# A change to a kernel

A Trainium2 kernel in raw Bass. Each change is traced through the code before it is run; then its result is given, and at the end why.

## The inputs

From the reference program:

~~~python
kernel_name = 'mk_vit_tower_cls_d1_tok_img1024_r4_bb9454'
~~~

The reference program's inputs, by name, type and shape:

~~~text
x: float32 [32, 3, 256, 256]
cls_tok: float32 [1, 1, 256]
L0_tok_scharr: float32 [2, 1, 3, 3]
L0_attn_w_qkv: float32 [256, 768]
L0_attn_b_qkv: float32 [768]
L0_attn_w_out: float32 [256, 256]
L0_attn_b_out: float32 [256]
L0_ffn_clip_x: float32 [1]
L0_ffn_clip_down: float32 [1]
L0_ffn_w_gate: float32 [704, 256]
L0_ffn_w_up: float32 [704, 256]
L0_ffn_w_down: float32 [256, 704]
~~~

## The kernel

This version passes the check below. Parts that the changes do not touch are left out, as marked.

~~~python
import concourse.bass as bass
from concourse import mybir
from contextlib import ExitStack
import numpy as np
B, CH, IMG, D = 32, 3, 256, 256
T = IMG + 1
H, HD = 16, 16
I = 704
P = 128
# ... lines 10 to 23 stand in the diff
EPS = 1e-5
NEG = -1e30
QMAX = 127.0
MAGIC = 1.5 * 2.0 ** 23
IT = (I + P - 1) // P
# ... lines 29 to 42 stand in the diff
                c[GK * dx + r + dy, C_BAND + GR * dy + r] = 1.0
    return c
def vit_tower(nc, x, cls_tok, scharr, w_qkv, b_qkv, w_out, b_out, clip_x, clip_down,
              w_gate, w_up, w_down, table, out):
# ... lines 47 to 54 stand in the diff
    with ctx:
        def sb(name, shape, dt=fp32):
            return ctx.enter_context(nc.sbuf_tensor(name, shape, dt))
        def sem(name):
            return ctx.enter_context(nc.semaphore(name))
        h2 = sb("h2", [P, B * QT, D])
        stat2 = sb("stat2", [P, 2, B * QT])
        colmax = sb("colmax", [P, B * QT + 1])
        tab = sb("tab", [P, C_END])
        ident = tab[:, C_ID:C_ID + P]
        half = sb("half", [P, QT])
        one = sb("one", [P, P])
# ... lines 67 to 84 stand in the diff
        clip = sb("clip", [P, 2])
        attention = ctx.enter_context(ExitStack())
# ... lines 87 to 99 stand in the diff
        ccol = sb("ccol", [P, KC])
        cstat = sb("cstat", [1, 6 + 2])
        gray = sb("gray", [P, QT, IMG])
        gst = sb("gst", [3 * GK, GB, IMG])
        habs = sb("habs", [P, QT, 2, IMG])
        st1 = sb("st1", [P, QT, 6])
        ag1 = sb("ag1", [P, QT, 2])
        ve1 = sb("ve1", [P, QT])
        rs1 = sb("rs1", [P, QT])
        st2 = sb("st2", [P, QT, 6])
        ag2 = sb("ag2", [P, QT, 2])
        ve2 = sb("ve2", [P, QT])
        rs2 = sb("rs2", [P, QT])
        xhat = sb("xhat", [P, QT, D])
        x2 = sb("x2", [P, QT, D])
# ... lines 115 to 126 stand in the diff
        den = sb("den", [P, 4 * 4 * IMG // P])
        def pb(name, shape):
            return attention.enter_context(nc.psum_tensor(name, shape, fp32))
        ST = [pb(f"ST{i}", [P, 2, 512]) for i in range(2)]
        SX = [pb(f"SX{i}", [P, 512]) for i in range(2)]
        G = pb("G", [P, 2, 512])
        s_const = sem("s_const")
        s_wo = sem("s_wo")
# ... lines 135 to 141 stand in the diff
        x_loaded = [sem(f"x_loaded{i}") for i in range(2)]
        gray_step = sem("gray_step")
        gray_saved = sem("gray_saved")
# ... lines 145 to 149 left out
        xhat_done = sem("xhat_done")
        xT_done = sem("xT_done")
        xT_ready = sem("xT_ready")
# ... lines 153 to 172 stand in the diff
        rec_done, rec_saved = sem("rec_done"), sem("rec_saved")
        rden_loaded = sem("rden_loaded")
        yn_done = sem("yn_done")
# ... lines 176 to 182 left out
        def wait(eng, s, b, per, k):
            if isinstance(b, int):
                if 0 <= b < B:
                    eng.wait_ge(s, b * per + k)
            else:
                eng.wait_ge(s, b * per + k)
        def valid(b):
            return not isinstance(b, int) or 0 <= b < B
# ... lines 191 to 200 left out
        def rows2(b):
            return slice(2 * b, 2 * b + 2) if isinstance(b, int) else bass.ds(b * 2, 2)
        w_loaded = sem("w_loaded")
        w_step = sem("w_step")
        w_pe, w_copied = sem("w_pe"), sem("w_copied")
        TW = [(w, k) for w in range(2) for k in range(IT)] + [(2, k) for k in range(KC)]
        def w_ready(w, k):
# ... lines 208 to 214 stand in the diff
            def const(dst, src, slow=False):
                sp.dma_start(dst, src, allow_slow_non_contiguous=slow).then_inc(s_const, 16)
            const(tab[:, :], table)
            const(wqkv[:, :, :], w_qkv.rearrange("(c p) n -> p c n", p=P))
            const(wo[:, :, :], w_out.rearrange("(c p) n -> p c n", p=P))
            const(bqk[:, :], b_qkv.rearrange("(c p) -> p c", p=P), slow=True)
            const(bv_row[:, :], b_qkv[2 * D:3 * D].rearrange("(o n) -> o n", o=1).broadcast_to([P, D]))
            for dx in range(3):
                for f in range(2):
                    const(taps[GK * dx:GK * dx + GK, f, :],
                          scharr[f, 0, :, dx].rearrange("(o n) -> o n", o=1).broadcast_to([GK, 3]), slow=True)
            const(crow[:, 0, :], cls_tok[0, :, :])
            const(crow[:, 2, :], b_out.rearrange("(o n) -> o n", o=1))
# ... lines 228 to 234 stand in the diff
            sp.dma_start(gray_dram[IMG + 1:IMG + 2, 0:IMG], zero[0:1, :]).then_inc(s_zero, 16)
            sp.dma_start(gray_dram[0:1, IMG:IMG + 2], zero[0:1, 0:2]).then_inc(s_zero, 16)
            sp.dma_start(gray_dram[IMG + 1:IMG + 2, IMG:IMG + 2], zero[0:1, 0:2]).then_inc(s_zero, 16)
            for col in (0, IMG + 1):
                for t in range(QT):
# ... lines 240 to 243 left out
            def load_x(b, par):
                src = xv[b] if isinstance(b, int) else xv[bass.ds(b, 1)].rearrange("o p c t w -> (o p) c t w")
# ... lines 246 to 248 left out
            def load_weights():
                sp.wait_ge(gray_step, 2 * B)
                for src, dst in ((w_gate, wraw[0]), (w_up, wraw[1])):
# ... lines 252 to 272 stand in the diff
                        sp.dma_start(den_dram[j:j + 1], yun[32 * j + HD:32 * j + HD + 1, :, :]
                                     ).then_inc(den_saved, 16)
                    wait(sp, rec_saved, bO - 1, 16, 16)
                    wait(sp, den_saved, bO, 64, 64)
                    sp.dma_start(den[:, :], spread(den_dram)).then_inc(den_loaded, 16)
                if valid(bO):
                    wait(sp, rec_done, bO, 1, 1)
                    sp.dma_start(spread(rec_dram), den[:, :]).then_inc(rec_saved, 16)
                    wait(sp, out_done, bO - 1, 1, 1)
                    wait(sp, rec_saved, bO, 16, 16)
# ... lines 283 to 301 stand in the diff
                    for t in range(QT):
                        sp.dma_start(gray_dram[1 + P * t:1 + P * t + P, 1:1 + IMG],
# ... lines 304 to 306 left out
                    for dx in range(3):
                        src = bass.AP(gray_dram.tensor, dx,
                                      [[IMG + 2, GK], [GR * (IMG + 2), GB], [1, IMG]])
# ... lines 310 to 314 left out
        def _(pool):
            count = [0]
            def fill(dst, value):
                nc.gpsimd.memset(dst, value).then_inc(s_init, 1)
                count[0] += 1
# ... lines 320 to 325 stand in the diff
            for i in range(2):
# ... lines 327 to 350 stand in the diff
                    src = lambda c: xin[par][:, c, :, :]
                    nc.gpsimd.tensor_tensor(gray[:, :, :], src(0), src(1), ALU.add).then_inc(gray_step, 1)
                    wait(pool, gray_step, n, 2, 1)
                    nc.gpsimd.tensor_tensor(gray[:, :, :], gray[:, :, :], src(2), ALU.add).then_inc(gray_step, 1)
                if valid(bC):
                    wait(pool, ln1, bC, LN, LN)
                    wait(pool, xhat_done, bC - 1, 2, 2)
                    nc.gpsimd.tensor_tensor(rs1[:, :], ve1[:, :], half[:, :], ALU.pow).then_inc(rs1_done, 1)
                if valid(bO):
# ... lines 360 to 396 stand in the diff
                    for t in range(QT):
                        nc.scalar.activation(habs[:, t, :, :], ST[0][:, t, :].rearrange("p (f w) -> p f w", f=2),
                                             ACT.Abs, scale=0.5).then_inc(abs_done, 1)
                if valid(n):
                    if isinstance(n, int):
                        act.wait_ge(x_loaded[par], 48 * (n // 2 + 1))
                    else:
# ... lines 404 to 414 stand in the diff
                        wait(act, v_done, bP, 1, 1)
                        nc.scalar.copy(xT[:, :, 1:T], SX[0][:, :].rearrange("p (c t) -> p c t", c=KC)
                                       ).then_inc(xT_ready, 1)
                if valid(bA):
                    for hp in range(H // 2):
                        g = hp // 2
                        wait(act, sT_done, bA, 8, hp + 1)
                        if hp % 2 == 0:
                            if g >= 2:
# ... lines 424 to 431 stand in the diff
                            wait(act, pv_done, bA, 4, 2)
                            wait(act, yn_done, bA - 1, 1, 1)
                            nc.scalar.copy(yun[:, 0:2, :], G[:, 0, :].rearrange("p (g t) -> p g t", g=2)
                                           ).then_inc(yun_ready, 1)
                    wait(act, pv_done, bA, 4, 4)
                    nc.scalar.copy(yun[:, 2:4, :], G[:, 1, :].rearrange("p (g t) -> p g t", g=2)
                                   ).then_inc(yun_ready, 1)
# ... lines 439 to 446 stand in the diff
                if w < 2:
                    dst = (wgT, wuT)[w][:, :, P * k:P * k + IW[k]]
                    nc.scalar.activation(dst, src[:, 0:2 * P].rearrange("p (c i) -> p c i", c=KC)[:, :, 0:IW[k]],
                                         ACT.Copy, bias=-MAGIC).then_inc(w_copied, 1)
                else:
                    src = ST[i % 2]
                    nc.scalar.activation(wdT[:, 0:4, P * k:P * k + P],
                                         src[:, 0, :].rearrange("p (i o) -> p i o", o=P), ACT.Copy, bias=-MAGIC)
                    nc.scalar.activation(wdT[:, 4, P * k:P * k + P], src[:, 1, 0:P], ACT.Copy, bias=-MAGIC)
                    nc.scalar.activation(wdT[0:IW[-1], 5, P * k:P * k + P], src[0:IW[-1], 1, P:2 * P],
                                         ACT.Copy, bias=-MAGIC).then_inc(w_copied, 1)
        @block.vector
        def _(dve):
# ... lines 460 to 471 stand in the diff
                    else:
                        nc.vector.scalar_tensor_tensor(cw[:, f, :], band, taps[:, f, dy:dy + 1], cw[:, f, :],
                                                       ALU.mult, ALU.add).then_inc(s_prep, 1)
# ... lines 475 to 478 left out
            nc.vector.tensor_scalar(cstat[:, 7:8], cstat[:, 7:8], EPS, None, ALU.add).then_inc(s_cst, 1)
            dve.wait_ge(s_crs, 1)
            nc.vector.tensor_scalar(crow[:, 1, :], crow[:, 0, :], cstat[:, 6:7], cstat[:, 7:8],
                                    ALU.subtract, ALU.mult).then_inc(s_cst, 1)
            dve.wait_ge(s_cpe, 1)
            nc.vector.tensor_copy(xT[:, :, 0], G[:, 0, 0:KC]).then_inc(s_cst, 1)
            dve.wait_ge(s_cpe, 2)
            nc.vector.tensor_tensor(ccol[:, :], G[:, 0, 4:4 + KC], bqk[:, 2 * KC:3 * KC], ALU.add).then_inc(s_cst, 1)
            dve.wait_ge(s_cpe, 3)
            nc.vector.tensor_tensor(crow[:, 3, :], G[0:1, 1, 0:D], crow[:, 2, :], ALU.add).then_inc(s_cst, 1)
            dve.wait_ge(s_cst, 7)
            nc.vector.tensor_tensor(crow[:, 3, :], crow[:, 3, :], crow[:, 0, :], ALU.add).then_inc(s_cst, 1)
            dve.wait_ge(s_cst, 8)
            nc.vector.bn_stats(cstat[:, 0:6], crow[:, 3, :]).then_inc(s_cst, 1)
            dve.wait_ge(s_cst, 9)
            nc.vector.bn_aggr(cstat[:, 6:8], cstat[:, 0:6]).then_inc(s_cst, 4)
# ... lines 495 to 504 stand in the diff
                for t in range(QT):
                    nc.vector.bn_stats(st[:, t, :], rows[:, t, :]).then_inc(s, 1)
                wait(dve, s, b, LN, 3)
                nc.vector.tensor_scalar(h2[:, rows2(b), :], rows[:, :, :], 1.0, None, ALU.mult)
                for t in range(QT):
# ... lines 510 to 512 left out
                nc.vector.tensor_scalar(ve[:, :], ag[:, :, 1], EPS, None, ALU.add).then_inc(s, 2)
# ... lines 514 to 538 left out
            def step(n, par):
                bC, bP, bA, bO = n - 1, n - 2, n - 3, n - 4
# ... lines 541 to 545 left out
                if valid(bO):
                    wait(dve, den_loaded, bO, 16, 16)
                    nc.vector.reciprocal(den[:, :], den[:, :]).then_inc(rec_done, 1)
                maxima(bA, range(6, 16))
                if isinstance(n, int) and n == FIN:
                    quantise(2)
                if valid(bO):
                    wait(dve, rden_loaded, bO, 64, 64)
# ... lines 554 to 564 stand in the diff
                    for k in range(KT):
                        nc.vector.tensor_tensor(
                            vaug[par][0:KEYS[k], k, :, 0:HD],
                            ST[1][0:KEYS[k], k // 2, D * (k % 2):D * (k % 2) + D].rearrange("p (h d) -> p h d", d=HD),
                            bv_row[0:KEYS[k], :].rearrange("p (h d) -> p h d", d=HD), ALU.add).then_inc(v_ready, 1)
                if valid(bC):
                    wait(dve, abs_done, bC, 2, 2)
                    wait(dve, xhat_done, bC - 1, 2, 2)
                    nc.vector.tensor_tensor(edge[:, :, :], habs[:, :, 0, :], habs[:, :, 1, :], ALU.add
                                            ).then_inc(ln1, 1)
                    stats(bC, edge, ln1, st1, ag1, ve1, lambda: wait(dve, rs1_done, bC - 1, 1, 1))
                if valid(bO):
                    wait(dve, out_done, bO, 1, 1)
# ... lines 578 to 580 left out
                if valid(bC):
                    wait(dve, rs1_done, bC, 1, 1)
                    wait(dve, xT_done, bC - 1, 1, 1)
                    for t in range(QT):
                        nc.vector.tensor_scalar(xhat[:, t, :], edge[:, t, :], ag1[:, t, 0:1], rs1[:, t:t + 1],
                                                ALU.subtract, ALU.mult).then_inc(xhat_done, 1)
                if valid(bO):
                    stats(bO, resid, ln2, st2, ag2, ve2, lambda: wait(dve, rs2_done, bO - 1, 1, 1))
                    wait(dve, rs2_done, bO, 1, 1)
                    for t in range(QT):
                        nc.vector.tensor_scalar(x2[:, t, :], resid[:, t, :], ag2[:, t, 0:1], rs2[:, t:t + 1],
                                                ALU.subtract, ALU.mult).then_inc(x2_step, 1)
                    wait(dve, x2_step, bO, XS, 2)
                    nc.vector.tensor_reduce(colmax[:, rows2(bO)], x2[:, :, :], AX.X, ALU.max,
                                            apply_absolute_value=True)
                    nc.vector.tensor_copy(stat2[:, 0, rows2(bO)], ag2[:, :, 0])
                    nc.vector.tensor_copy(stat2[:, 1, rows2(bO)], rs2[:, :]).then_inc(x2_step, 2)
            pipeline(dve, step)
        @block.tensor
        def _(pe):
            mm = nc.tensor.matmul
# ... lines 602 to 608 stand in the diff
            last.then_inc(s_cpe, 1)
            pe.wait_ge(s_cst, 5)
            for m in range(KC):
                for c in range(KC):
                    last = mm(G[:, 0, 4 + m:5 + m], wqkv[:, c, 2 * D + P * m:2 * D + P * m + P], xT[:, c, 0:1],
                              start=c == 0, stop=c == KC - 1)
            last.then_inc(s_cpe, 1)
            pe.wait_ge(s_cst, 6)
            for m in range(KC):
# ... lines 618 to 659 stand in the diff
                    w, k = TW[i]
                    pe.wait_ge(w_step, w_ready(w, k))
                    if i >= 2:
                        pe.wait_ge(w_copied, i - 1)
                    if w < 2:
                        for c in range(KC):
                            last = nc.tensor.transpose(ST[i % 2][:, 0, P * c:P * c + IW[k]],
                                                       wraw[w][0:IW[k], k, P * c:P * c + P], ident[0:IW[k], 0:IW[k]])
# ... lines 668 to 672 left out
            def step(n, par):
                bC, bP, bA, bO = n - 1, n - 2, n - 3, n - 4
                odd = 1 - par
                def keys():
                    if valid(bP):
                        wait(pe, xT_ready, bP, 1, 1)
                        wait(pe, exp_done, bO, 8, 8)
# ... lines 680 to 684 left out
                def queries(m):
                    if valid(bP):
                        if m == 0:
                            wait(pe, yun_ready, bO, 2, 2)
# ... lines 689 to 693 left out
                def values(ks):
                    if valid(bP):
                        if ks[0] == 0:
                            wait(pe, kx_ready, bP, 4, 4)
# ... lines 698 to 704 left out
                def edges(t):
                    if valid(bC):
                        if t == 0:
                            wait(pe, gst_loaded, bC, 48, 48)
                            wait(pe, exp_done, bO, 8, 8)
                        for f in range(2):
                            for j in range(4):
                                last = mm(ST[0][32 * j:32 * j + 32, t, IMG * f:IMG * f + IMG], cw[:, f, :],
                                          gst[:, 4 * t + j, :], start=True, stop=True)
# ... lines 714 to 742 stand in the diff
                    pe.wait_ge(exp_done, 8 * B)
                    turn(range(0, 2 * IT))
                if valid(bO):
                    wait(pe, yn_done, bO, 1, 1)
                    wait(pe, max_done, bA, H, H)
                    for t in range(QT):
# ... lines 749 to 752 left out
                def transposes():
                    if valid(bC):
                        wait(pe, xhat_done, bC, 2, 2)
                        wait(pe, max_done, bA, H, H)
                        for c in range(KC):
                            for t in range(QT):
                                last = nc.tensor.transpose(SX[0][:, IMG * c + P * t:IMG * c + P * t + P],
# ... lines 760 to 766 stand in the diff
                    wait(pe, qx_ready, bP, 4, 4)
                    for hp in range(H // 2):
                        if hp >= 2:
                            wait(pe, exp_done, bA, 8, hp - 1)
                        scores_t(bA, odd, hp)
                        if hp >= 3 and hp % 2 == 1:
                            outputs(bA, odd, hp // 2 - 1)
# ... lines 774 to 781 left out
        def sb(name, shape, dt=fp32):
            return ctx.enter_context(nc.sbuf_tensor(name, shape, dt))
        h_dram = nc.dram_tensor("h_dram", [NB, P, IT, TB], fp32, kind="Internal").ap()
        TT = TB // P
# ... lines 786 to 851 left out
        def _(sp):
# ... lines 853 to 870 left out
            def load(n, par):
# ... lines 872 to 874 left out
                if on(m):
                    b = at2(m)
                    waitb(sp, oy_ready, m, 1, 1)
                    for i in range(2):
# ... lines 879 to 881 left out
                        sp.dma_start(dst[1:T].rearrange("(t p) d -> p t d", p=P),
                                     oy[par][:, QT * i:QT * i + QT, :]).then_inc(o_saved[par], 16)
# ... lines 884 to 890 left out
        def _(pool):
            pool.wait_ge(c_step, 5)
            nc.gpsimd.tensor_tensor(cst2[:, 7:8], cst2[:, 7:8], half[0:NC, 0:1], ALU.pow).then_inc(c_pool, 1)
# ... lines 894 to 897 left out
            def add(n, par):
                if on(n - 2):
# ... lines 900 to 902 left out
                    rows = slice(b * TT * D, (b + 1) * TT * D) if isinstance(b, int) else \
                        bass.ds(b * (TT * D), TT * D)
                    nc.gpsimd.tensor_tensor(o, o, h2f[:, rows], ALU.add).then_inc(oy_ready, 1)
            pipe2(pool, add)
        @block.scalar
        def _(act):
            nc.scalar.activation(sg[:, :], clip[:, :], ACT.Exp, scale=-1.0).then_inc(sig_act, 1)
            act.wait_ge(c_pe, 3)
            nc.scalar.activation(xqTc[:, :, :], XP[:, 0, 0:KC * NC].rearrange("p (c t) -> p c t", c=KC),
                                 ACT.Copy, bias=-MAGIC).then_inc(c_act, 1)
# ... lines 913 to 917 left out
            def first(n, par):
                bT, bG = n - 1, n - 2
                if on(n):
# ... lines 921 to 923 left out
                    for t in range(TT):
                        i = tile_of(n, t, 1)
                        nc.scalar.activation(xn[par][:, t, :], h2f[:, tile_of(n, t, D)], ACT.Identity,
                                             bias=nbias[:, i], scale=stat2[:, 1, i]).then_inc(xnorm, 1)
                if on(bG):
                    for k in range(IT):
# ... lines 930 to 934 left out
                        nc.scalar.activation(silu[0:IW[k], k % 2, :], GU[k % 3][0:IW[k], 0, :], ACT.Silu,
                                             scale=gsc[0:IW[k], k:k + 1]).then_inc(silu_done, 1)
# ... lines 937 to 946 left out
            def second(n, par):
                m = n - 1
                if on(m):
# ... lines 950 to 953 left out
                    nc.scalar.activation(hq[1 - par][0:IW[-1], IT - 1, :], h[0:IW[-1], IT - 1, :],
                                         ACT.Copy, bias=-MAGIC).then_inc(hq_ready, 1)
            pipe2(act, second)
        @block.vector
        def _(dve):
# ... lines 959 to 974 left out
            nc.vector.tensor_copy(sd_row[:, :], GU[2][:, 1, 0:D]).then_inc(sd_copied, 1)
# ... lines 976 to 1004 left out
            def first(n, par):
                b = n - 2
                if on(b):
                    h = h_of(b, par)
                    for k in range(IT):
# ... lines 1010 to 1015 left out
                        nc.vector.tensor_tensor(h[0:IW[k], k, :], silu[0:IW[k], k % 2, :],
                                                GU[k % 3][0:IW[k], 1, :], ALU.mult).then_inc(prod_done, 1)
                if on(n):
                    waitb(dve, xnorm, n, TT, TT)
                    nc.vector.tensor_scalar(xn[par][:, :, :], xn[par][:, :, :], ainv[:, 0:1], MAGIC,
                                            ALU.mult, ALU.add).then_inc(xquant, 1)
# ... lines 1022 to 1024 left out
                if on(b):
                    waitb(dve, prod_done, b, IT, IT)
                    at = slice(b, b + 1) if isinstance(b, int) else bass.ds(b, 1)
# ... lines 1028 to 1056 left out
            def second(n, par):
# ... lines 1058 to 1073 left out
                if on(m):
# ... lines 1075 to 1078 left out
                    for i in range(2):
                        waitb(dve, down_done, m, 2, i + 1)
                        nc.vector.tensor_tensor(oy[par][:, 2 * i:2 * i + 2, :],
                                                GU[i][:, par, :].rearrange("p (t d) -> p t d", t=2),
                                                sd_row2[:, :, :], ALU.mult).then_inc(oscaled, 1)
# ... lines 1084 to 1086 left out
        def _(pe):
            mm = nc.tensor.matmul
            mm(GU[2][0:NC, 0, 0:D], one[0:1, 0:NC], crow[0:1, 3, :], start=True, stop=True).then_inc(c_pe, 1)
# ... lines 1090 to 1143 left out
def kernel(x, cls_tok, L0_tok_scharr, L0_attn_w_qkv, L0_attn_b_qkv, L0_attn_w_out, L0_attn_b_out,
# ... lines 1145 to 1147 left out
    given = dict(x=x, cls_tok=cls_tok, scharr=L0_tok_scharr, w_qkv=L0_attn_w_qkv, b_qkv=L0_attn_b_qkv,
                 w_out=L0_attn_w_out, b_out=L0_attn_b_out, clip_x=L0_ffn_clip_x, clip_down=L0_ffn_clip_down,
# ... lines 1150 to 1157 left out
~~~

## The check

Each version is built for the chip and then run in the instruction-level simulator with its race detector on. The run must end, and the outputs must be finite and agree with the reference within bounds. A version can fail by a data race, a semaphore race, a deadlock, NaN or inf, wrong values, a read of memory that it has not written, or a refusal by the build. The simulator fills memory that was never written with NaN and refuses most reads of bytes that still belong to an earlier tile.

## Change 1, to the kernel above

~~~diff
--- before.py
+++ after.py
@@ -10,14 +10,15 @@
 QT = IMG // P
 KC = D // P
 KT = 3
-KW = (T + KT - 1) // KT
+KW = P
 KEYS = [min(KW, T - KW * k) for k in range(KT)]
 Q0 = [0] + [KW * k - 1 for k in range(1, KT)]
 QN = [IMG - q for q in Q0]
 QAT = [sum(QN[:k]) for k in range(KT)]
-MW = KW - 1
-Q_SLOT, K_SLOT = (0, 1, 2, 0, 1, 0), (0, 0, 0, 1, 1, 2)
-SR = len(Q_SLOT) * HD
+QEND = QAT[-1] + QN[-1]
+NQ = 4
+S0, S1 = T, 0
+SD = S0 + 1 - (S1 + P + 1)
 GB, GR = 8, IMG // 8
 GK = GR + 2
 GRAY = (0.2989, 0.587, 0.114)
@@ -29,14 +30,18 @@
 IW = [min(P, I - P * k) for k in range(IT)]
 TB = 512
 NB = B * IMG // TB
-C_ID, C_MS, C_MT, C_BAND = 0, P, P + P + 1, P + P + 1 + KW
-C_END = C_BAND + 3 * GR
+C_ID, C_MS, C_BAND = 0, P, 2 * P
+C_HALF = C_BAND + 3 * GR
+C_ROW = C_HALF + 2
+C_END = C_ROW + 2
 def shape_constants():
     c = np.zeros((P, C_END), np.float32)
     p = np.arange(P)[:, None]
     c[:, C_ID:C_ID + P] = p == np.arange(P)
-    c[:, C_MS:C_MS + P + 1] = np.where(np.arange(P + 1) > p + 1, NEG, 0.0)
-    c[:, C_MT:C_MT + KW] = np.where(p > np.arange(KW), NEG, 0.0)
+    c[:, C_MS:C_MS + P] = np.where(np.arange(P) > p, NEG, 0.0)
+    for e in range(2):
+        c[:, C_HALF + e] = (p[:, 0] // HD) % 2 == e
+        c[:, C_ROW + e] = p[:, 0] % (2 * HD) == HD * (1 - e)
     for dy in range(3):
         for dx in range(3):
             for r in range(GR):
@@ -47,8 +52,6 @@
     fp32, bf16 = mybir.dt.float32, mybir.dt.bfloat16
     ALU, ACT, AX = mybir.AluOpType, mybir.ActivationFunctionType, mybir.AxisListType
     gray_dram = nc.dram_tensor("gray_dram", [IMG + 2, IMG + 2], fp32, kind="Internal").ap()
-    q_dram = nc.dram_tensor("q_dram", [2, 3, D, IMG], bf16, kind="Internal").ap()
-    k_dram = nc.dram_tensor("k_dram", [2, 3, D, T], bf16, kind="Internal").ap()
     den_dram = nc.dram_tensor("den_dram", [4, 4, IMG], fp32, kind="Internal").ap()
     rec_dram = nc.dram_tensor("rec_dram", [4, 4, IMG], fp32, kind="Internal").ap()
     ctx = ExitStack()
@@ -67,18 +70,9 @@
         crow = sb("crow", [1, 4, D])
         wraw = [sb("wg_raw", [P, IT, D]), sb("wu_raw", [P, IT, D])]
         xin = [w.rearrange("p (c t) w -> p c t w", c=CH) for w in wraw]
-        kqr = sb("kqr", [P, 3 * KC * T])
-        kx, kr = [kqr[:, KC * T * i:KC * T * (i + 1)].rearrange("p (c t) -> p c t", c=KC) for i in range(2)]
-        qx = kqr[:, 2 * KC * T:2 * KC * T + KC * IMG].rearrange("p (c t) -> p c t", c=KC)
-        wraw.append(kqr[:, 0:KC * I].rearrange("p (k i) -> p k i", k=KC))
-        kpart_ = sb("kpart", [P, 3 * KC * T], bf16)
-        qpart_ = sb("qpart", [P, 3 * KC * IMG], bf16)
-        kpart = kpart_[:, :].rearrange("p (s c t) -> p s c t", s=3, c=KC)
-        qpart = qpart_[:, :].rearrange("p (s c t) -> p s c t", s=3, c=KC)
-        wgT, wuT = [w[:, 0:KC * I].rearrange("p (c i) -> p c i", c=KC) for w in (kpart_, qpart_)]
-        qst_ = sb("qst0", [P, H, IMG], bf16)
-        qst = [qst_[0:SR + 2, :, :]]
-        wdT = qst_[:, 0:IT, :]
+        wraw.append(sb("wd_raw", [P, KC, I]))
+        wgT, wuT = [sb(name, [P, KC, I], bf16) for name in ("wgT", "wuT")]
+        wdT = sb("wdT", [P, IT, D], bf16)
         wsc = [sb("wg_sc", [P, IT]), sb("wu_sc", [P, IT]), sb("wd_sc", [P, KC])]
         winv = [sb("wg_inv", [P, IT]), sb("wu_inv", [P, IT]), sb("wd_inv", [P, KC])]
         sdiag = sb("sdiag", [P, KC, P])
@@ -87,13 +81,14 @@
         def sb(name, shape, dt=fp32):
             return attention.enter_context(nc.sbuf_tensor(name, shape, dt))
         ident_b = sb("ident_b", [P, P], bf16)
-        mask_s = sb("mask_s", [P, P + 1], bf16)
-        mask_t = sb("mask_t", [P, KW], bf16)
+        mask_s = sb("mask_s", [P, QT, P], bf16)
         wqkv = sb("wqkv", [P, KC, 3 * D])
         wo_pad = sb("wo_pad", [P, 4, D])
         wo = sb("wo", [P, KC, D])
         bqk = sb("bqk", [P, 6])
-        bq4 = sb("bq4", [P, KC])
+        qs = sb("qs", [P, 2])
+        qb = sb("qb", [P, KC, 2])
+        kb = sb("kb", [P, KC, 2])
         bv_row = sb("bv_row", [P, D])
         taps = sb("taps", [3 * GK, 2, 3])
         cw = sb("cw", [3 * GK, 2, GR])
@@ -115,12 +110,10 @@
         edge = sb("edge", [P, QT, D])
         resid = sb("resid", [P, QT, D])
         xT = sb("xT", [P, KC, T])
-        qr = sb("qr", [P, KC, IMG])
-        kst = [sb(f"kst{i}", [SR + 2, H, T + 1], bf16) for i in range(2)]
-        qst.append(sb("qst1", [SR + 2, H, IMG], bf16))
+        kx = [sb(f"kx{i}", [P, NQ, T]) for i in range(2)]
+        qx = [sb(f"qx{i}", [P, NQ, IMG]) for i in range(2)]
         vaug = [sb(f"vaug{i}", [P, KT, H, 32]) for i in range(2)]
-        mneg = sb("mneg", [P, QT, H])
-        mpart = sb("mpart", [H, 2, IMG], bf16)
+        mneg = sb("mneg", [P, QT, NQ, P])
         prob = sb("prob", [P, 2, 4, 512])
         yun = sb("yun", [P, 4, IMG])
         yn = sb("yn", [P, 4, IMG])
@@ -135,7 +128,6 @@
         s_zero = sem("s_zero")
         s_init = sem("s_init")
         s_prep = sem("s_prep")
-        s_bq4 = sem("s_bq4")
         s_cst = sem("s_cst")
         s_crs = sem("s_crs")
         s_cpe = sem("s_cpe")
@@ -153,20 +145,14 @@
         k_done, q_done, v_done = sem("k_done"), sem("q_done"), sem("v_done")
         kx_ready, qx_ready = sem("kx_ready"), sem("qx_ready")
         v_ready = sem("v_ready")
-        k_rest, q_rest = sem("k_rest"), sem("q_rest")
-        k_mid, q_mid = sem("k_mid"), sem("q_mid")
-        k_low, q_low = sem("k_low"), sem("q_low")
         gray_scaled = sem("gray_scaled")
-        k_saved, q_saved = sem("k_saved"), sem("q_saved")
-        kst_loaded = [sem(f"kst_loaded{i}") for i in range(2)]
-        qst_loaded = [sem(f"qst_loaded{i}") for i in range(2)]
         s_done = sem("s_done")
         max_done = sem("max_done")
         mT_done = sem("mT_done")
-        msplit = sem("msplit")
-        m_loaded = sem("m_loaded")
+        qm_ready = sem("qm_ready")
         sT_done = sem("sT_done")
         exp_done = sem("exp_done")
+        sel_done = sem("sel_done")
         pv_done = sem("pv_done")
         yun_ready = sem("yun_ready")
         den_saved, den_loaded = sem("den_saved"), sem("den_loaded")
@@ -208,7 +194,7 @@
             return w * (1 + 2 * 2 + 2 * IT) + (1 + 2 * 2 if w < 2 else 1 + 2) + 2 * (k + 1)
         W_READY = w_ready(2, KC - 1) + KC
         FIN = B + LAST - 1
-        N_CONST, N_WO, N_INIT = 13, 5, 5 + 2 * (3 + KT)
+        N_CONST, N_WO, N_INIT = 13, 5, 6 + 2 * (1 + KT)
         block = attention.enter_context(nc.Block())
         @block.sync
         def _(sp):
@@ -228,7 +214,7 @@
             sp.wait_ge(s_init, 3)
             for j in range(4):
                 sp.dma_start(wo_pad[32 * j:32 * j + HD, :, :],
-                             w_out.rearrange("(g j d) n -> j d g n", g=4, j=4)[j]).then_inc(s_wo, 16)
+                             w_out.rearrange("(c j e d) n -> j e d c n", c=KC, j=4, e=2)[j]).then_inc(s_wo, 16)
             sp.dma_start(wo_pad[HD:HD + 1, 0, :], b_out.rearrange("(o n) -> o n", o=1)).then_inc(s_wo, 16)
             zero = yn[:, 0, :]
             sp.dma_start(gray_dram[0:1, 0:IMG], zero[0:1, :]).then_inc(s_zero, 16)
@@ -252,21 +238,17 @@
                     sp.dma_start(dst[:, 0:IT - 1, :], src[0:P * (IT - 1)].rearrange("(k p) d -> p k d", p=P)
                                  ).then_inc(w_loaded, 16)
                     sp.dma_start(dst[0:IW[-1], IT - 1, :], src[P * (IT - 1):I]).then_inc(w_loaded, 16)
-                sp.wait_ge(k_low, B)
-                sp.wait_ge(q_low, B)
                 sp.dma_start(wraw[2][:, :, :], w_down.rearrange("(k p) i -> p k i", p=P)).then_inc(w_loaded, 16)
                 for i, c in enumerate((clip_x, clip_down)):
                     sp.dma_start(clip[:, i:i + 1], c.rearrange("(o n) -> o n", o=1).broadcast_to([P, 1])
                                  ).then_inc(w_loaded, 16)
             def step(n, par):
-                bP, bO = n - 2, n - 4
+                bO = n - 4
                 if valid(n + 1):
                     wait(sp, gray_step, n - 1, 2, 2)
                     load_x(n + 1, 1 - par)
                 def spread(dram):
                     return dram.rearrange("j g t -> (j g t)").rearrange("(p f) -> p f", p=P)
-                stacks = ((kpart, k_dram, kst, kst_loaded, k_low, k_saved, K_SLOT, T),
-                          (qpart, q_dram, qst, qst_loaded, q_low, q_saved, Q_SLOT, IMG))
                 if valid(bO):
                     wait(sp, yun_ready, bO, 2, 2)
                     for j in range(4):
@@ -283,19 +265,6 @@
                     for j in range(4):
                         sp.dma_start(yn[32 * j:32 * j + 32, :, :], rec_dram[j:j + 1].broadcast_to([32, 4, IMG])
                                      ).then_inc(rden_loaded, 16)
-                if valid(bP):
-                    for part, dram, stk, loaded, low, saved, slots, width in stacks:
-                        wait(sp, low, bP, 1, 1)
-                        for i in range(3):
-                            sp.dma_start(dram[par, i].rearrange("(c p) t -> p c t", p=P),
-                                         part[:, i, :, :]).then_inc(saved, 16)
-                    for part, dram, stk, loaded, low, saved, slots, width in stacks:
-                        wait(sp, sT_done, bP - 2, 8, 8)
-                        wait(sp, saved, bP, 48, 48)
-                        for s, i in enumerate(slots):
-                            sp.dma_start(stk[par][HD * s:HD * s + HD, :, 0:width],
-                                         dram[par, i].rearrange("(h d) t -> d h t", d=HD)
-                                         ).then_inc(loaded[par], 16)
                 if valid(n):
                     wait(sp, gray_step, n, 2, 2)
                     wait(sp, gst_loaded, n - 1, 48, 48)
@@ -320,6 +289,7 @@
                 pool.wait_ge(s_init, count[0])
             fill(yn[:, :, :], 0.0)
             fill(prob[:, :, :, :], 0.0)
+            fill(mneg[:, :, :, :], 0.0)
             fill(wo_pad[:, :, :], 0.0)
             fill(half[:, :], -0.5)
             fill(one[:, :], 1.0)
@@ -327,24 +297,10 @@
                 fill(vaug[i][:, :, :, :], 0.0)
                 for k in range(KT):
                     fill(vaug[i][0:KEYS[k], k, :, HD:HD + 1], 1.0)
-                fill(kst[i][SR:SR + 2, :, 0:T], 1.0)
-                fill(kst[i][:, :, T:T + 1], 0.0)
             pool.wait_ge(s_cst, 3)
             nc.gpsimd.tensor_tensor(cstat[:, 7:8], cstat[:, 7:8], half[0:1, 0:1], ALU.pow).then_inc(s_crs, 1)
             def step(n, par):
-                bC, bP, bO = n - 1, n - 2, n - 4
-                if valid(bP):
-                    for x_, rest, part, ready, rested, low in (
-                            (kx, kr, kpart, kx_ready, k_rest, k_low), (qx, qr, qpart, qx_ready, q_rest, q_low)):
-                        wait(pool, ready, bP, 4, 4)
-                        wait(pool, low, bP - 1, 1, 1)
-                        nc.gpsimd.tensor_tensor(rest[:, :, :], x_[:, :, :], part[:, 0, :, :], ALU.subtract
-                                                ).then_inc(rested, 1)
-                if valid(bP):
-                    for rest, part, mid, low in ((kr, kpart, k_mid, k_low), (qr, qpart, q_mid, q_low)):
-                        wait(pool, mid, bP, 1, 1)
-                        nc.gpsimd.tensor_tensor(part[:, 2, :, :], rest[:, :, :], part[:, 1, :, :], ALU.subtract
-                                                ).then_inc(low, 1)
+                bC, bA, bO = n - 1, n - 3, n - 4
                 if valid(n):
                     wait(pool, gray_scaled, n, 3, 3)
                     wait(pool, gray_saved, n - 1, 32, 32)
@@ -360,37 +316,34 @@
                     wait(pool, ln2, bO, LN, LN)
                     wait(pool, x2_step, bO - 1, XS, XS)
                     nc.gpsimd.tensor_tensor(rs2[:, :], ve2[:, :], half[:, :], ALU.pow).then_inc(rs2_done, 1)
+                if valid(bA):
+                    for g in range(NQ):
+                        pool.wait_ge(s_init, N_INIT)
+                        wait(pool, exp_done, bA, 8, 2 * g + 2)
+                        p = prob[:, g % 2, :, 0:2 * IMG].rearrange("p j (k q) -> p j k q", k=2)[:, :, :, 0:P - 1]
+                        nc.gpsimd.affine_select(p, p, [[0, 4], [-1, 2], [1, P - 1]], ALU.is_ge, 0.0, base=1,
+                                                channel_multiplier=-1).then_inc(sel_done, 1)
             pipeline(pool, step)
         @block.scalar
         def _(act):
             act.wait_ge(s_const, 16 * N_CONST)
-            nc.scalar.mul(bq4[:, :], bqk[:, 0:KC], HD ** -0.5).then_inc(s_bq4, 1)
-            act.wait_ge(s_bq4, 1)
+            act.wait_ge(s_prep, 2 + 5)
             def step(n, par):
                 bC, bP, bA = n - 1, n - 2, n - 3
                 if valid(bP):
                     wait(act, k_done, bP, 1, 1)
-                    wait(act, k_rest, bP - 1, 1, 1)
-                    wait(act, k_saved, bP - 1, 48, 48)
+                    wait(act, sT_done, bP - 2, 8, 8)
                     for m in range(KC):
-                        nc.scalar.activation(kpart[:, 0, m, :], ST[1][:, m, 0:T], ACT.Identity,
-                                             bias=bqk[:, KC + m:KC + m + 1]).then_inc(kx_ready, 1)
-                        nc.scalar.activation(kx[:, m, :], ST[1][:, m, 0:T], ACT.Identity,
-                                             bias=bqk[:, KC + m:KC + m + 1]).then_inc(kx_ready, 1)
+                        for e in range(2):
+                            nc.scalar.activation(kx[par][:, 2 * m + e, :], ST[1][:, m, 0:T], ACT.Identity,
+                                                 bias=kb[:, m, e:e + 1], scale=tab[:, C_HALF + e:C_HALF + e + 1]
+                                                 ).then_inc(kx_ready, 1)
                     wait(act, q_done, bP, 1, 1)
-                    wait(act, q_rest, bP - 1, 1, 1)
-                    wait(act, q_saved, bP - 1, 48, 48)
                     for m in range(KC):
-                        nc.scalar.activation(qpart[:, 0, m, :], G[:, 1, IMG * m:IMG * m + IMG], ACT.Identity,
-                                             bias=bq4[:, m:m + 1], scale=HD ** -0.5).then_inc(qx_ready, 1)
-                        nc.scalar.activation(qx[:, m, :], G[:, 1, IMG * m:IMG * m + IMG], ACT.Identity,
-                                             bias=bq4[:, m:m + 1], scale=HD ** -0.5).then_inc(qx_ready, 1)
-                def middle(rest, part, rested, mid):
-                    if valid(bP):
-                        wait(act, rested, bP, 1, 1)
-                        nc.scalar.copy(part[:, 1, :, :], rest[:, :, :]).then_inc(mid, 1)
-                middle(kr, kpart, k_rest, k_mid)
-                middle(qr, qpart, q_rest, q_mid)
+                        for e in range(2):
+                            nc.scalar.activation(qx[par][:, 2 * m + e, :], G[:, 1, IMG * m:IMG * m + IMG],
+                                                 ACT.Identity, bias=qb[:, m, e:e + 1], scale=qs[:, e:e + 1]
+                                                 ).then_inc(qx_ready, 1)
                 if valid(bC):
                     wait(act, conv_done, bC, 1, 1)
                     wait(act, ln1, bC - 1, LN, 1)
@@ -404,11 +357,6 @@
                         act.wait_ge(x_loaded[par], (n - par) * 24 + 48)
                     for c in range(CH):
                         nc.scalar.mul(xin[par][:, c, :, :], xin[par][:, c, :, :], GRAY[c]).then_inc(gray_scaled, 1)
-                if valid(bA):
-                    wait(act, msplit, bA, 2, 2)
-                    for i in range(2):
-                        act.dma_start(qst[1 - par][SR + i:SR + i + 1, :, :],
-                                      mpart[:, i, :]).then_inc(m_loaded, 16)
                 def copy_xT():
                     if valid(bC):
                         wait(act, xT_done, bC, 1, 1)
@@ -424,8 +372,8 @@
                                 wait(act, pv_done, bA, 4, g - 1)
                             else:
                                 wait(act, pv_done, bA - 1, 4, 3 + g)
-                        nc.scalar.activation(prob[0:KW, g % 2, 2 * (hp % 2):2 * (hp % 2) + 2, :],
-                                             ST[hp % 2][0:KW, :, :], ACT.Exp).then_inc(exp_done, 1)
+                        nc.scalar.activation(prob[:, g % 2, 2 * (hp % 2):2 * (hp % 2) + 2, 0:QEND],
+                                             ST[hp % 2][:, :, 0:QEND], ACT.Exp).then_inc(exp_done, 1)
                         if hp == XT_AT + 1:
                             copy_xT()
                         if hp == 7:
@@ -439,8 +387,6 @@
                 else:
                     copy_xT()
             pipeline(act, step)
-            act.wait_ge(k_saved, 48 * B)
-            act.wait_ge(q_saved, 48 * B)
             for i, (w, k) in enumerate(TW):
                 act.wait_ge(w_pe, i + 1)
                 src = ST[i % 2][:, 0, :]
@@ -460,12 +406,19 @@
             dve.wait_ge(s_const, 16 * N_CONST)
             dve.wait_ge(s_init, N_INIT)
             nc.vector.tensor_copy(ident_b[:, :], ident).then_inc(s_prep, 1)
-            nc.vector.tensor_copy(mask_s[:, :], tab[:, C_MS:C_MS + P + 1]).then_inc(s_prep, 1)
-            nc.vector.tensor_copy(mask_t[:, :], tab[:, C_MT:C_MT + KW]).then_inc(s_prep, 1)
+            for t in range(QT):
+                last = nc.vector.tensor_copy(mask_s[:, t, :], tab[:, C_MS:C_MS + P])
+            last.then_inc(s_prep, 1)
+            nc.vector.tensor_scalar(qs[:, :], tab[:, C_HALF:C_HALF + 2], HD ** -0.5, None, ALU.mult).then_inc(s_prep, 1)
+            for c in range(KC):
+                nc.vector.tensor_scalar(qb[:, c, :], tab[:, C_HALF:C_HALF + 2], bqk[:, c:c + 1], HD ** -0.5,
+                                        ALU.mult, ALU.mult).then_inc(s_prep, 1)
+                nc.vector.scalar_tensor_tensor(kb[:, c, :], tab[:, C_HALF:C_HALF + 2], bqk[:, KC + c:KC + c + 1],
+                                               tab[:, C_ROW:C_ROW + 2], ALU.mult, ALU.add).then_inc(s_prep, 1)
             for f in range(2):
                 for dy in range(3):
                     band = tab[0:3 * GK, C_BAND + GR * dy:C_BAND + GR * dy + GR]
-                    dve.wait_ge(s_prep, 3 + 3 * f + dy)
+                    dve.wait_ge(s_prep, 7 + 3 * f + dy)
                     if dy == 0:
                         nc.vector.tensor_scalar(cw[:, f, :], band, taps[:, f, dy:dy + 1], None, ALU.mult
                                                 ).then_inc(s_prep, 1)
@@ -495,10 +448,11 @@
             def maxima(b, heads):
                 if valid(b):
                     for h in heads:
-                        wait(dve, s_done, b, H, h + 1)
-                        bank = SX[h % 2]
-                        nc.vector.tensor_reduce(mneg[:, 0, h:h + 1], bank[:, 0:P + 1], AX.X, ALU.max, negate=True)
-                        nc.vector.tensor_reduce(mneg[:, 1, h:h + 1], bank[:, P + 1:P + 1 + T], AX.X, ALU.max,
+                        wait(dve, s_done, b, H // 2, h // 2 + 1)
+                        bank, i, row = SX[h % 2], h // NQ, 32 * (h % NQ) + HD * (1 - h // NQ % 2)
+                        nc.vector.tensor_reduce(mneg[:, 0, i, row:row + 1], bank[:, S0:S0 + P + 1], AX.X, ALU.max,
+                                                negate=True)
+                        nc.vector.tensor_reduce(mneg[:, 1, i, row:row + 1], bank[:, S1:S1 + T], AX.X, ALU.max,
                                                 negate=True).then_inc(max_done, 1)
             def stats(b, rows, s, st, ag, ve, free):
                 wait(dve, s, b, LN, 1)
@@ -554,11 +508,9 @@
                     nc.vector.tensor_tensor(yn[:, :, :], yun[:, :, :], yn[:, :, :], ALU.mult).then_inc(yn_done, 1)
                 if valid(bA):
                     wait(dve, mT_done, bA, 1, 1)
-                    wait(dve, m_loaded, bA - 1, 32, 32)
-                    nc.vector.tensor_copy(mpart[:, 0, :], G[0:H, 0, 0:IMG]).then_inc(msplit, 1)
-                    wait(dve, msplit, bA, 2, 1)
-                    nc.vector.tensor_tensor(mpart[:, 1, :], G[0:H, 0, 0:IMG], mpart[:, 0, :], ALU.subtract
-                                            ).then_inc(msplit, 1)
+                    x = qx[1 - par][:, :, :].rearrange("p i q -> p (i q)")
+                    nc.vector.tensor_tensor(x, x, G[:, :, :].rearrange("p b f -> p (b f)"), ALU.add
+                                            ).then_inc(qm_ready, 1)
                 if valid(bP):
                     wait(dve, v_done, bP, 1, 1)
                     wait(dve, pv_done, bP - 2, 4, 4)
@@ -602,7 +554,7 @@
             pe.wait_ge(s_const, 16 * N_CONST)
             pe.wait_ge(s_wo, 16 * N_WO)
             pe.wait_ge(s_init, N_INIT)
-            pe.wait_ge(s_prep, 9)
+            pe.wait_ge(s_prep, 13)
             pe.wait_ge(s_cst, 4)
             for c in range(KC):
                 last = mm(G[:, 0, c:c + 1], crow[:, 1, P * c:P * c + P], one[0:1, 0:1], start=True, stop=True)
@@ -618,42 +570,42 @@
                 last = mm(G[0:1, 1, 0:D], ccol[:, m:m + 1], wo[:, m, :], start=m == 0, stop=m == KC - 1)
             last.then_inc(s_cpe, 1)
             pe.wait_ge(s_cst, 8)
-            def scores(b, par, heads):
+            def scores(b, par, pairs):
                 if not valid(b):
                     return
-                for h in heads:
-                    if h >= 2:
-                        wait(pe, max_done, b, H, h - 1)
-                    elif h == 0:
+                for u in pairs:
+                    if u >= 1:
+                        wait(pe, max_done, b, H, 2 * u)
+                    else:
                         wait(pe, xT_ready, b + 1, 1, 1)
-                    elif h == 1:
                         wait(pe, ln2, b - 2, LN, 1)
-                    bank, at = SX[h % 2], 0
-                    for t in range(QT):
-                        n = P * (t + 1) + 1
-                        mm(bank[:, at:at + n], qst[par][0:SR, h, P * t:P * t + P], kst[par][0:SR, h, 0:n],
-                           start=True, stop=False)
-                        last = mm(bank[:, at + n - P - 1:at + n], ident_b[:, :], mask_s[:, :], start=False, stop=True)
-                        at += n
+                        wait(pe, kx_ready, b, 4, 4)
+                        wait(pe, qx_ready, b, 4, 4)
+                    for t, at, n in ((1, S1, T), (0, S0, P + 1)):
+                        for r in range(2):
+                            i, rows = u // 2, slice(32 * (2 * (u % 2) + r), 32 * (2 * (u % 2) + r) + 32)
+                            mm(SX[r][:, at:at + n], qx[par][rows, i, P * t:P * t + P], kx[par][rows, i, 0:n],
+                               start=t == 1, stop=False)
+                    for r in range(2):
+                        o = SX[r][:, S1 + P + 1:S1 + P + 1 + 2 * SD].rearrange("p (t k) -> p t k", t=2)[:, :, 0:P]
+                        last = mm(o, ident_b[:, :], mask_s[:, :, :], start=False, stop=True)
                     last.then_inc(s_done, 1)
             def scores_t(b, par, hp):
-                bank = ST[hp % 2]
-                for e in range(2):
-                    h = 2 * hp + e
-                    for k in range(KT):
-                        o = bank[0:KW, e, QAT[k]:QAT[k] + QN[k]]
-                        mm(o, kst[par][:, h, KW * k:KW * k + KW], qst[par][:, h, Q0[k]:IMG], start=True, stop=False)
-                        off = 1 if k == 0 else 0
-                        last = mm(o[:, 0:MW], ident_b[:, 0:KW], mask_t[:, off:off + MW],
-                                  start=False, stop=True)
+                i = hp // 2
+                for k in range(KT):
+                    for r in range(2):
+                        rows = slice(32 * (2 * (hp % 2) + r), 32 * (2 * (hp % 2) + r) + 32)
+                        last = mm(ST[hp % 2][0:KEYS[k], r, QAT[k]:QAT[k] + QN[k]],
+                                  kx[par][rows, i, KW * k:KW * k + KEYS[k]], qx[par][rows, i, Q0[k]:IMG],
+                                  start=True, stop=True)
                 last.then_inc(sT_done, 1)
             def outputs(b, par, g):
-                wait(pe, exp_done, b, 8, 2 * g + 2)
+                wait(pe, sel_done, b, 4, g + 1)
                 for k in range(KT):
                     for j in range(4):
                         o = G[32 * j:32 * j + 32, g // 2, IMG * (g % 2) + Q0[k]:IMG * (g % 2) + IMG]
-                        last = mm(o, vaug[par][:, k, 4 * g + j, :],
-                                  prob[:, g % 2, j, QAT[k]:QAT[k] + QN[k]], start=k == 0, stop=k == KT - 1)
+                        last = mm(o, vaug[par][0:KEYS[k], k, 8 * (g // 2) + 2 * j + g % 2, :],
+                                  prob[0:KEYS[k], g % 2, j, QAT[k]:QAT[k] + QN[k]], start=k == 0, stop=k == KT - 1)
                 last.then_inc(pv_done, 1)
             def turn(tiles):
                 for i in tiles:
@@ -714,29 +666,24 @@
                         if t == QT - 1:
                             last.then_inc(conv_done, 1)
                 keys()
-                if valid(bA):
-                    if isinstance(n, int):
-                        pe.wait_ge(kst_loaded[odd], 96 * (bA // 2 + 1))
-                        pe.wait_ge(qst_loaded[odd], 96 * (bA // 2 + 1))
-                    else:
-                        pe.wait_ge(kst_loaded[odd], (bA - odd) * 48 + 96)
-                        pe.wait_ge(qst_loaded[odd], (bA - odd) * 48 + 96)
-                scores(bA, odd, range(0, 2))
+                scores(bA, odd, range(0, 1))
                 queries(0)
-                scores(bA, odd, range(2, 4))
+                scores(bA, odd, range(1, 2))
                 queries(1)
-                scores(bA, odd, range(4, 6))
+                scores(bA, odd, range(2, 3))
                 edges(0)
-                scores(bA, odd, range(6, 8))
-                scores(bA, odd, range(8, 10))
+                scores(bA, odd, range(3, 5))
                 edges(1)
-                scores(bA, odd, range(10, 16))
+                scores(bA, odd, range(5, 8))
                 values([0])
                 if valid(bA):
                     wait(pe, max_done, bA, H, H)
                     wait(pe, yun_ready, bO, 2, 2)
-                    for t in range(QT):
-                        last = nc.tensor.transpose(G[0:H, 0, P * t:P * t + P], mneg[:, t, :], ident)
+                    wait(pe, qx_ready, bP, 4, 4)
+                    for i in range(NQ):
+                        for t in range(QT):
+                            at = IMG * (i % 2) + P * t
+                            last = nc.tensor.transpose(G[:, i // 2, at:at + P], mneg[:, t, i, :], ident)
                     last.then_inc(mT_done, 1)
                 values([1, 2])
                 if isinstance(n, int) and n == FIN:
@@ -760,7 +707,7 @@
                                                            xhat[:, t, P * c:P * c + P], ident)
                         last.then_inc(xT_done, 1)
                 if valid(bA):
-                    wait(pe, m_loaded, bA, 32, 32)
+                    wait(pe, qm_ready, bA, 1, 1)
                     wait(pe, abs_done, bC, 2, 2)
                     wait(pe, v_ready, bP, 3, 3)
                     wait(pe, v_ready, bA, 3, 3)
~~~

### Trace

1. Hunks in order.
- Constants: KW = 128, `QEND`, `NQ`, `S0`, `S1`, `SD`, new `tab` columns.
- `q_dram` and `k_dram` removed.
- SBUF: `kqr`, `kpart`, `qpart`, `qst`, `kst`, `qr`, `mpart` removed; `wd_raw`, `wgT`, `wuT`, `wdT`, `kx[2]`, `qx[2]`, `qs`, `qb`, `kb`, a wide `mneg` added.
- Semaphores: the split and stack ones removed; `qm_ready`, `sel_done` added.
- SP: new `w_out` pattern for `wo_pad`; stack DMAs removed.
- Pool: a new `mneg` fill, split work removed, `affine_select` added.
- ACT: masked, scaled copies into kx/qx; exp over all partitions.
- DVE: prep, `maxima` indices, the add into `qx`.
- PE: paired scores on 32-row tiles, `scores_t`, `outputs`, eight transposes into G.

2. Shapes. KEYS = [128, 128, 1], Q0 = [0, 127, 255], QN = [256, 129, 1], QAT = [0, 256, 385], QEND = 386. In SX, t=1 takes columns 0..256 and t=0 takes 257..385. SD = 258 − 129 = 129, so the mask output covers 129..256 (keys 129+j for t=1) and 258..385 (keys 1+j for t=0). `np.arange(P) > p` forbids j > p in both, which is the causal rule key ≤ query+1. The slice ends at 387, inside 512.

3. Does the t=0 matmul with `start=t == 1` false add to old data? The t=1 matmul on the same bank has start set. By the Trainium skill's PSUM page that clears the bits of the whole bank on the written quadrants, so columns 257..385 are overwritten and the mask then adds. The row tiles r=0 and r=1 write different banks, and the next pair waits `max_done` at 2u. This holds.

4. Heads. Pair u and row r give h = 2u+r, i = h//4, block h%4; `maxima` uses the same i and block. Row 32*(h%4)+16*(1−i%2) is where `C_ROW` puts 1 into `kx` and where `qx` holds 0. Transposing `mneg` lands at i*256+q in flattened G, matching `"p i q -> p (i q)"`. The add therefore brings −max into the score product. `mneg` is zero elsewhere from its fill.

5. Counts. `s_prep`: 1+1+1+4 = 7, ACT waits 7; the six `cw` steps make 13, PE waits 13. `s_init`: yn, prob, mneg, wo_pad, half, one, then 2*(1+3), total 14 = N_INIT. `s_done` gives 8 per image and is waited as `H // 2`, `h // 2 + 1`. These agree.

6. Which other waits use `s_init`? SP has the unchanged `sp.wait_ge(s_init, 3)` before the `wo_pad` DMAs. Formerly fills 1, 2, 3 were yn, prob, wo_pad. Now `fill(mneg[:, :, :, :], 0.0)` is third and wo_pad is fourth. At value 3 only yn, prob and mneg are zeroed, so the SP DMAs into `wo_pad[32*j:32*j+HD, :, :]` and the Pool memset of `wo_pad` are unordered. `w_out` has no other order on this queue: `const` DMAs precede it without a Pool wait. This is a write-write race, present on every run that gets as far as executing.

7. The same DMA's source: `w_out.rearrange("(c j e d) n -> j e d c n", c=KC, j=4, e=2)[j]`. Sizes: c=2, j=4, e=2, d=16, n=256. Taking [j] leaves [2, 16, 2, 256]. The destination is [16, 4, 256]. The old source `"j d g n"` left [16, 4, 256], equal to the destination. Now the rank differs and the leading dimension is 2 against 16 partitions; only the element count, 16384, agrees.

8. Could a flat-order reading make it right? `outputs` uses head 8*(g//2)+2j+g%2, so slot g must be c = g//2, e = g%2, with d on the partition. Flat destination index (d', g) picks e*16+d = 2d'+g//2 and c = g%2. For d'=1, g=0 this is d=2, e=0 rather than d=1. The data would be wrong even if such a copy were taken. Its common refinement needs 2, 8, 2, 2, 256, five dims. Most other printed DMAs give both sides the same shape, with `"(o n) -> o n"` added merely to match; the page text does not state the builder's rule, yet a copy between such shapes has no legal element-wise meaning.

9. Exp. `ST[hp % 2][:, :, 0:QEND]` reads column 385 on all partitions. `scores_t` for k=2 writes `ST[hp % 2][0:1, r, 385:386]` only. For ST[0] the edges matmuls have filled the whole bank earlier. For ST[1], bank 1, keys are read as 0:T and values as columns 0:256 for k=2, so partitions 1..127 of column 385 have no printed writer before the first odd hp. The writing lines of `keys` and `values` are left out. That would be a read of unwritten PSUM, though `outputs` takes only `prob[0:1, ...]` there.

10. Select: base 1, −p, −k, +q. For k=0, p ≤ q+1 is kept; for k=1, p ≤ j. Columns 127 and 383 need no cut. `pool.wait exp_done` at 2g+2 precedes it and `sel_done` at g+1 precedes the PV matmuls. Pool's earlier `ln2` wait depends on DVE work fed before `scores_t`, so no cycle shows.

11. Reuse. `kx[par]` and `qx[par]` are rewritten after `sT_done` of bP−2. G is taken by the transposes after `qx_ready` of bP and `yun_ready` of bO, and by PV after `qm_ready`. Removed semaphores have no printed leftover waits. SBUF shrinks: the two kst alone held about 16.5 KB per partition, more than the new kx pair.

12. Weighing. Three faults stand: the mismatched `wo_pad` DMA (step 7), the early `s_init` wait (step 6), the unwritten column (step 9). The first is met while the kernel is being built, before any simulation; the race comes next if the copy is accepted. The forecast is a build refusal at the `w_out` DMA, with a data race on `wo_pad` as the alternative.

Verdict before the run: the build refuses it (chance of passing: 3 in 100).

### Result

The version failed with a data race.

~~~text
RaceCondition: Single-core race (core 0)
WRITE(wo_pad) without proper synchronization with prior op WRITE(wo_pad) that updates s_wo to 16, but this WRITE only waited on s_wo >= 0. The prior op is SDMA packets on HWDGE queue of SP (qSPDynamicHW) engines 0,1,2,3,4,5,6,7,8,9,10,11,12,13,14,15 (#13 on engine 0).
Prior Instruction I-66 :  SP DMACopy wait:S[s_init]>=3 out=[dt.float32@wo_pad_set:[[1024, 16], [256, 4], [1, 256]]] in=[dt.float32@in_w_out_set:[[256, 32], [32768, 2], [1, 256]]] queue=qSPDynamicHW mode=Copy oob_is_err=True cce_op=AluOpType.bypass single_packet=False ant_dge_precooked=False  update:S[s_wo]+=16
Current Instruction I-483 :  PL Memset wait:S[s_init]>=3 out=[dt.float32@wo_pad_set:[[1024, 128], [1, 1024]]] mode=Const constant=0  update:S[s_init]++1
~~~

## Trying a fix

Step 6: the `I-66` DMA waits `s_init` for 3, the state in which memset `I-483` starts; it needs 4. Steps 8 and 9 name two further faults: `w_out` rows need slot c = g//2, e = g%2, and exp must skip unwritten partitions of column 385.

~~~diff
--- before.py
+++ after.py
@@ -195,5 +195,5 @@
         W_READY = w_ready(2, KC - 1) + KC
         FIN = B + LAST - 1
-        N_CONST, N_WO, N_INIT = 13, 5, 6 + 2 * (1 + KT)
+        N_CONST, N_WO, N_INIT = 13, 4 * KC + 1, 6 + 2 * (1 + KT)
         block = attention.enter_context(nc.Block())
         @block.sync
@@ -212,8 +212,9 @@
             const(crow[:, 0, :], cls_tok[0, :, :])
             const(crow[:, 2, :], b_out.rearrange("(o n) -> o n", o=1))
-            sp.wait_ge(s_init, 3)
+            sp.wait_ge(s_init, 4)
             for j in range(4):
-                sp.dma_start(wo_pad[32 * j:32 * j + HD, :, :],
-                             w_out.rearrange("(c j e d) n -> j e d c n", c=KC, j=4, e=2)[j]).then_inc(s_wo, 16)
+                for c in range(KC):
+                    sp.dma_start(wo_pad[32 * j:32 * j + HD, 2 * c:2 * c + 2, :],
+                                 w_out.rearrange("(c j e d) n -> c j d e n", c=KC, j=4, e=2)[c, j]).then_inc(s_wo, 16)
             sp.dma_start(wo_pad[HD:HD + 1, 0, :], b_out.rearrange("(o n) -> o n", o=1)).then_inc(s_wo, 16)
             zero = yn[:, 0, :]
@@ -373,6 +374,8 @@
                             else:
                                 wait(act, pv_done, bA - 1, 4, 3 + g)
-                        nc.scalar.activation(prob[:, g % 2, 2 * (hp % 2):2 * (hp % 2) + 2, 0:QEND],
-                                             ST[hp % 2][:, :, 0:QEND], ACT.Exp).then_inc(exp_done, 1)
+                        nc.scalar.activation(prob[:, g % 2, 2 * (hp % 2):2 * (hp % 2) + 2, 0:QAT[-1]],
+                                             ST[hp % 2][:, :, 0:QAT[-1]], ACT.Exp)
+                        nc.scalar.activation(prob[0:KEYS[-1], g % 2, 2 * (hp % 2):2 * (hp % 2) + 2, QAT[-1]:QEND],
+                                             ST[hp % 2][0:KEYS[-1], :, QAT[-1]:QEND], ACT.Exp).then_inc(exp_done, 1)
                         if hp == XT_AT + 1:
                             copy_xT()
~~~

At 4 the `wo_pad` memset has completed, and the DMAs follow it. Eight copies of equal shape [16, 2, 256] plus the bias make `N_WO` 9, which PE waits for in full. The exp reads only what `scores_t` wrote, and `exp_done` still counts one per pair, on the later of two in-order instructions. The risks are a left-out wait on `s_wo`, and a further fault in the attention rewrite that the race hid. A pass is more likely than not. Chance of passing: 68 in 100.

The patched version passed the check.

The run confirms that the patched version builds, runs race-free and agrees with the reference; it was not run on a chip. Waiting for 4 cures the race and orders the copies only after the fill that they overwrite. The row order and the split exp were not run alone, so the run does not show that either was needed. The patch gives up the single copy per `j` and the single exp per pair.

## Why change 1 failed

The deciding rule comes from the code: a count on a shared semaphore names a fill only by its position in the sequence. In the passing kernel `wo_pad` was the third fill, so the unchanged wait protected it there.

The row order has its own rule. The lowered shapes show that the builder took two sides of unequal shape and equal element count. Paired in flat order, destination row d', slot g receives source row 32j + 2d' + g//2 + 128(g%2). `outputs` needs 32j + d' + 128(g//2) + 16(g%2). One copy per `c`, with the same shape on both sides, gives the latter; no run tested the old order without the race.

A chip would be exposed to the race too. The Trainium skill's overview says the engines run in parallel and synchronize only through semaphores, so a late memset could zero weights already landed. The PE waits on both `s_wo` and `s_init`, which shows both writes finished, not which came last.

The trace in hindsight. Step 6 found the fault and called it present on every run that executes; step 12 ranked it below a build refusal. Step 8 held that a copy between the unequal shapes found in step 7 has "no legal element-wise meaning". The message shows that the copy built. With a race provable from the code and no printed rule for refusal, the race should have ranked first. Step 8's "five dims" objection also falls, since the copy was lowered with three on each side.

Step 8's arithmetic stands: in flat order the `wo_pad` rows would be misplaced, which would give wrong values (not run).

Step 9's unwritten column 385 of `ST[1]` was not tested by the failing run. The patched version no longer reads it outside partition 0, so its pass does not show whether the check would have objected.

To carry over. When a fill is inserted into a sequence counted on one semaphore, renumber the fills and recheck every fixed-count wait on it, not only the total. Rank a race that the code proves above a refusal for which no rule is printed.
